# A change to a kernel

A Trainium2 kernel in Tile for eight cores. Each change is traced through the code before it is run; then its result is given, and at the end why.

## The inputs

From the reference program:

~~~python
kernel_name = 'mk_conv_preact_d2_conv_nhwc192_r2_d35baf'
~~~

The reference program's inputs, by name, type and shape, before any split over the cores:

~~~text
x: bfloat16 [2, 128, 128, 96]
L0_conv_w_qkv: bfloat16 [1, 1, 96, 288]
L0_conv_b_qkv: bfloat16 [288]
L0_conv_w_dw: bfloat16 [3, 3, 1, 288]
L0_conv_b_dw: bfloat16 [288]
L0_conv_temperature: bfloat16 [1, 4, 1, 1]
L0_conv_w_out: bfloat16 [1, 1, 96, 96]
L0_conv_b_out: bfloat16 [96]
~~~

## The kernel

This version passes the check below. Parts that the changes do not touch are left out, as marked.

~~~python
import contextlib
import numpy as np
import concourse.bass as bass
from concourse import mybir
from concourse.libnrt import PhysicalAddress, get_dma_mask_from_physical, logical_to_physical_core_id
ET = mybir.EngineType
ALU = mybir.AluOpType
ACTF = mybir.ActivationFunctionType
AX = mybir.AxisListType
BF = mybir.dt.bfloat16
F16 = mybir.dt.float16
F32 = mybir.dt.float32
I32 = mybir.dt.int32
G8 = [list(range(8))]
MAGIC = 192.0
BIG = 1.0e30
def input_shard_spec():
    return {}
def _np_bf(a):
    import ml_dtypes
# ... lines 21 to 31 stand in the diff
    g3 = (ch[:, None] // 3 == ch[None, :] // 3).astype(np.float32) / 49152.0
    hmask = np.where(ch[:, None] // 24 == ch[None, :] // 24, 0.0, -BIG).astype(np.float32)
    blk = np.zeros((128, 128), np.float32)
    for t in range(4):
        blk[32 * t:32 * t + 24, 32 * t:32 * t + 32] = 1.0
    big = np.full((128, 3, 24, 3), BIG, np.float32)
    wgt = np.zeros((128, 3, 24, 3), np.float32)
    dlt = np.zeros((128, 24, 3), np.float32)
    sel = np.zeros((128, 4, 8, 3, 3), np.float32)
    for t in range(4):
        for a in range(24):
            ki, h = divmod(a, 8)
            p = 32 * t + a
            dlt[p, a, :] = 1.0
            sel[p, t, h, ki, :] = 1.0
            for kj in range(3):
                f = h * 9 + ki * 3 + kj
                for b in range(24):
                    ki2, h2 = divmod(b, 8)
                    for kj2 in range(3):
                        f2 = h2 * 9 + ki2 * 3 + kj2
# ... lines 53 to 61 stand in the diff
    for ki in range(3):
        for i in range(126):
            sh[i, ki, i + ki] = 1.0
    row = np.zeros((128, 128 + 384), np.float32)
    row[0, :128] = -MAGIC * cw
    row[0, 128:] = np.tile(cc, 4)
    c["cb"] = _np_bf(np.concatenate([idf, sh.reshape(128, -1), sel.reshape(128, -1), row], axis=1))
    c["cnt"] = np.ascontiguousarray(cw[:, None] * cc[None, :])
    off = np.zeros((1, 36, 8), np.float32)
    for t in range(4):
        for j in range(9):
            for v in range(1, 9):
                f = 8 * j + (8 - v)
                h, k = divmod(f, 9)
                ki, kj = divmod(k, 3)
                off[0, t * 9 + j, v - 1] = ((t * 3 + ki) * 8 + h) * 96 + kj
    io = np.tile(np.arange(1, 9, dtype=np.float32), (1, 36, 1))
    c["off"] = np.concatenate([off, io], axis=0).reshape(1, -1)
    hm = np.zeros((4, 96), np.float32)
    for i in range(96):
        hm[i // 24, i] = 1.0
    c["hm"] = hm
    return c
def _runs(j):
    res = []
    f, end = 8 * j, 8 * j + 8
    while f < end:
        h, k = divmod(f, 9)
        ki, kj = divmod(k, 3)
        left = min(end, 9 * (h + 1)) - f
        if kj == 0 and left >= 3:
            n = left // 3
            res.append((h, ki, n, 0, 3, f - 8 * j))
            f += 3 * n
        else:
            n = min(3 - kj, left)
            res.append((h, ki, 1, kj, n, f - 8 * j))
            f += n
    return res
def kernel(tc, ins, outs):
    nc = tc.nc
    C = _consts()
    cd = {k: nc.inline_tensor(v, name="cst_" + k) for k, v in C.items()}
    x = ins["x"].rearrange("b h w c -> (b h) w c")
    of = outs[0].rearrange("b h w c -> (b h) w c")
    w_qkv = ins["L0_conv_w_qkv"].rearrange("a b c o -> (a b c) o")
    b_qkv = ins["L0_conv_b_qkv"].rearrange("(a o) -> a o", a=1)
    w_dw = ins["L0_conv_w_dw"].rearrange("a b c o -> c (a b o)")
    b_dw = ins["L0_conv_b_dw"].rearrange("(a o) -> a o", a=1)
    temp = ins["L0_conv_temperature"].rearrange("a h b c -> h (a b c)")
    w_out = ins["L0_conv_w_out"].rearrange("a b c o -> (a b c) o")
    b_out = ins["L0_conv_b_out"].rearrange("(a o) -> a o", a=1)
    pid = nc.sync.partition_id()
    pida = nc.scalar.partition_id()
    pidv = nc.vector.partition_id()
    v = nc.vector
    act = nc.scalar
# ... lines 119 to 134 stand in the diff
        gp.dma_start(out=wq[96:97, :], in_=b_qkv)
# ... lines 136 to 197 stand in the diff
            with tc.collective(replica_groups=G8, shared_outs=[gat[:]], sems=1) as cc:
                inc = cc.remote_dma_broadcast_einops(gat[:], pay[:], remote_sem=cc.sems[0], repeat="R p f -> S p R f")
                cc.wait_inc(cc.sems[0], inc, acquire=[gat[:]])
# ... lines 201 to 283 stand in the diff
            v.scalar_tensor_tensor(lg[:], lp[:], rqt[:], hmask, ALU.mult, ALU.add)
            nm = P.tile([96, 1], F32, name="nm")
            v.tensor_reduce(nm[:], lg[:], axis=AX.X, op=ALU.max, negate=True)
            ex = P.tile([96, 96], F32, name="ex")
            ssum = P.tile([96, 1], F32, name="ssum")
            act.activation(ex[:], lg[:], ACTF.Exp, bias=nm[:], scale=1.0, accum_out=ssum[:])
            rs = P.tile([96, 1], F32, name="rs")
# ... lines 291 to 352 stand in the diff
        GA = GS[:].rearrange("p t k h c -> p t (k h) c")
        c8 = P.tile([128, 36], F32, name="c8")
        offi = P.tile([1, 36], I32, name="offi")
        with tc.psum_pool(name="ps_h", bufs=1) as PH:
            bt = PH.tile([128, 24, 5], F32, name="bt")
            et = PH.tile([128, 3, 24, 3], F32, name="et")
            v.memset(bt[:], 0.0)
            v.memset(et[:], 0.0)
            for kj, c_, first, last in ((0, 0, 1, 0), (0, 1, 0, 1), (1, 1, 1, 0), (1, 94, 0, 1), (2, 94, 1, 0), (2, 95, 0, 1)):
                for t in range(4):
                    pe.matmul(et[32 * t:32 * t + 24, kj, :, :], GA[0:126, t, :, c_], GA[0:126, t, :, c_ - kj:c_ - kj + 3],
                              start=bool(first), stop=bool(last), tile_position=(0, 32 * t))
            for c_ in range(2, 94):
                for t in range(4):
                    pe.matmul(bt[32 * t:32 * t + 24, :, :], GA[0:126, t, :, c_], GA[0:126, t, :, c_ - 2:c_ + 3],
                              start=(c_ == 2), stop=(c_ == 93), tile_position=(0, 32 * t))
            gm = P.tile([128, 3, 24, 3], F32, name="gm")
            ets = P.tile([128, 3, 24, 3], F32, name="ets")
            act.copy(ets[:], et[:])
            for kj in range(3):
                v.tensor_tensor(gm[:, kj, :, :], bt[:, :, 2 - kj:5 - kj], ets[:, kj, :, :], ALU.add)
            dg = P.tile([128, 24, 3], F32, name="dg")
            for kj in range(3):
                v.tensor_tensor(dg[:, :, kj], gm[:, kj, :, kj], dlt[:, :, kj], ALU.mult)
            sq = PH.tile([128, 24, 3], F32, name="sq")
            pe.matmul(sq[:].rearrange("p a b -> p (a b)"), blk, dg[:].rearrange("p a b -> p (a b)"), start=True, stop=True)
            D = P.tile([128, 3, 72], F32, name="D")
            v.scalar_tensor_tensor(D[:].rearrange("p a b -> p (a b)"), gm[:].rearrange("p a b c -> p (a b c)"), -2.0,
                                   bigm.rearrange("p a b c -> p (a b c)"), ALU.mult, ALU.add)
            v.tensor_tensor(D[:], D[:], sq[:].rearrange("p a b -> p (a b)").unsqueeze(1).broadcast_to([128, 3, 72]), ALU.add)
            mn = P.tile([128, 3], F32, name="mn")
            v.tensor_reduce(mn[:], D[:], axis=AX.X, op=ALU.min)
            v.tensor_tensor(D[:], D[:], mn[:].unsqueeze(2).broadcast_to([128, 3, 72]), ALU.is_equal)
            v.tensor_tensor(D[:], D[:], wgt.rearrange("p a b c -> p a (b c)"), ALU.mult)
            nn = P.tile([128, 3], BF, name="nn")
            v.tensor_reduce(nn[:], D[:], axis=AX.X, op=ALU.max)
            ns = P.tile([128, 96, 3], BF, name="ns")
            v.tensor_tensor(ns[:], sel, nn[:].unsqueeze(1).broadcast_to([128, 96, 3]), ALU.mult)
            rr = PH.tile([128, 36, 8], F32, name="rr")
            pe.matmul(rr[:].rearrange("p a b -> p (a b)"), onesb[:], ns[:].rearrange("p a b -> p (a b)"), start=True, stop=True)
            um = P.tile([128, 36], F32, name="um")
            v.tensor_reduce(um[:], rr[:], axis=AX.X, op=ALU.min)
            eq = P.tile([1, 36, 8], F32, name="eq")
            v.tensor_tensor(eq[:], offt[:, 1, :, :], um[0:1, :].unsqueeze(2).broadcast_to([1, 36, 8]), ALU.is_equal)
            v.tensor_tensor(eq[:], eq[:], offt[:, 0, :, :], ALU.mult)
            offf = P.tile([1, 36], F32, name="offf")
            v.tensor_reduce(offf[:], eq[:], axis=AX.X, op=ALU.add)
            v.tensor_copy(offi[:], offf[:])
            ec = P.tile([128, 36, 8], F32, name="ec")
            v.tensor_tensor(ec[:], rr[:], um[:].unsqueeze(2).broadcast_to([128, 36, 8]), ALU.is_equal)
            v.tensor_reduce(c8[:], ec[:], axis=AX.X, op=ALU.add)
            v.tensor_scalar(c8[:], c8[:], 0.125, None, ALU.mult)
        land = P.tile([128, 4, 8, 8, 96], BF, name="land")
        GF = GS[:].rearrange("p t k h c -> p (t k h c)")
        mg = P.tile([128, 1], F32, name="mg")
        gp.memset(mg[:], MAGIC - 0.5)
        with tc.sbuf_pool(name="sb3", bufs=2) as P3, tc.sbuf_pool(name="sb4", bufs=6) as P4, tc.psum_pool(name="ps_z", bufs=3) as PZ, contextlib.ExitStack() as ctx:
            cc = ctx.enter_context(tc.collective(replica_groups=G8, shared_outs=[land[:]], sems=4))
            for t in range(4):
                fl = P3.tile([128, 72, 94], BF, name="fl")
                for j in range(9):
                    pr_ = P4.tile([128, 8, 94], F16, name="pr_")
                    ov = v.value_load(offi[0:1, 9 * t + j:9 * t + j + 1], min_val=0, max_val=9216 - 94)
                    mu = GF[0:126, bass.ds(ov, 94)]
                    for (h, ki, nki, kj, nkj, q) in _runs(j):
                        i0 = GS[0:126, t, ki:ki + nki, h, :]
                        oo = pr_[0:126, q:q + nki * nkj, :].rearrange("p (a b) c -> p a b c", a=nki)
                        if nki == 1:
                            ap0 = bass.AP(tensor=i0.tensor, offset=i0.offset + kj, ap=[list(i0.ap[0]), [1, nkj], [1, 94]])
                            v.tensor_tensor(oo[:, 0], ap0, mu.unsqueeze(1).broadcast_to([126, nkj, 94]), ALU.mult)
                        else:
                            ap0 = bass.AP(tensor=i0.tensor, offset=i0.offset + kj, ap=[list(i0.ap[0]), list(i0.ap[1]), [1, nkj], [1, 94]])
                            v.tensor_tensor(oo, ap0, mu.unsqueeze(1).unsqueeze(1).broadcast_to([126, nki, nkj, 94]), ALU.mult)
                    act.activation(fl[0:126, 8 * j:8 * j + 8, :], pr_[0:126, :, :], ACTF.Identity,
                                   bias=mg[0:126, :], scale=c8[0:126, 9 * t + j:9 * t + j + 1])
                res = P3.tile([128, 8, 96], BF, name="res")
                flk = fl[:].rearrange("p (h k) c -> p h k c", k=9)
                for hq in range(2):
                    pz = PZ.tile([128, 4, 96], F32, name="pz")
                    pe.matmul(pz[:].rearrange("p a b -> p (a b)"), cwr, ccr, start=True, stop=False)
                    for k in range(9):
                        ki, kj = divmod(k, 3)
                        pe.matmul(pz[:, :, kj:kj + 94], sh[0:126, ki, :], flk[0:126, 4 * hq:4 * hq + 4, k, :], start=False, stop=(k == 8))
                    v.tensor_tensor(res[:, 4 * hq:4 * hq + 4, :], pz[:], base[:, 8 * t + 4 * hq:8 * t + 4 * hq + 4, :], ALU.add)
                for arm in tc.SwitchCoreId([ET.Pool, ET.SP], n=256):
                    r = arm.logical % 8
                    b0 = arm.logical - r
                    tp = logical_to_physical_core_id(b0, arm.node_id_4)
                    pa = PhysicalAddress.from_phys(tp, node_id=arm.node_id_4)
                    masks = [get_dma_mask_from_physical(logical_to_physical_core_id(b0 + k, arm.node_id_4), tp) for k in range(8)]
# ... lines 443 to 452 left out
~~~

## The check

Each version is built for the chip and then run in the instruction-level simulator with its race detector on. The run must end, and the outputs must be finite and agree with the reference within bounds. A version can fail by a data race, a semaphore race, a deadlock, NaN or inf, wrong values, a read of memory that it has not written, or a refusal by the build. The simulator fills memory that was never written with NaN and refuses most reads of bytes that still belong to an earlier tile. Tile gives a tile its slot at its first write; tiles of one tag take their slots in the order in which the code first writes them, while other ready work may be reordered; a deadlock over slots is found when the kernel is built. The race detector takes semaphore waits and drains, with what follows from them, as order. Queue order serves between TensorE's matmuls and transposes, except in the row-tile case below; on another engine it does not order a compute instruction's write after an earlier compute instruction's read, whatever the distance. It also counts as data races, when nothing orders them, two engines on one PSUM bank and 32-partition quadrant, reads included; two matmuls from different row tiles of one tiling mode into one bank and quadrant; and two Pool instructions in which different Q7 cores both read or both write the same 16 partitions, the cores being counted from each operand's start partition. A wait on an engine's compute instruction covers its earlier compute instructions. Most reads of SBUF or PSUM bytes last written under another tensor's name are refused, padding included.

## Change 1, to the kernel above

~~~diff
--- before.py
+++ after.py
@@ -21,11 +21,16 @@
     return np.ascontiguousarray(a).astype(ml_dtypes.bfloat16)
 def _consts():
     c = {}
-    tab = np.zeros((8, 128, 4), np.float32)
+    tab = np.zeros((8, 128, 8), np.float32)
     for r in range(8):
         tab[r, :, 0] = float(r % 4 != 0)
         tab[r, :, 1] = float(r % 4 != 3)
         tab[r, :, 2] = float(r >= 4)
+        tab[r, :, 3] = -float(r % 4 == 0)
+        tab[r, :, 4] = -float(r % 4 == 3)
+        tab[r, :, 5] = -1.0
+        tab[r, 0, 5] = -float(r % 4 == 0)
+        tab[r, 33, 5] = -float(r % 4 == 3)
     c["tab"] = tab
     idf = np.eye(128, dtype=np.float32)
     ch = np.arange(96)
@@ -53,9 +58,9 @@
                         wgt[p, kj, b, kj2] = 8 - f2 % 8
                         if f // 8 == f2 // 8 and f != f2:
                             big[p, kj, b, kj2] = 0.0
+    c["cf1"] = np.concatenate([idf, np.pad(g3, ((0, 32), (0, 0))), np.pad(hmask, ((0, 32), (0, 0)))], axis=1)
     c["cf"] = np.concatenate([
-        idf, np.pad(g3, ((0, 32), (0, 0))), np.pad(hmask, ((0, 32), (0, 0))), blk,
-        big.reshape(128, -1), wgt.reshape(128, -1), dlt.reshape(128, -1)], axis=1)
+        blk, big.reshape(128, -1), wgt.reshape(128, -1), dlt.reshape(128, -1)], axis=1)
     cw = np.array([min(i, 2, 127 - i) + 1 for i in range(128)], np.float32)
     cc = np.array([min(i, 2, 95 - i) + 1 for i in range(96)], np.float32)
     sh = np.zeros((128, 3, 128), np.float32)
@@ -119,16 +124,21 @@
     pe = nc.tensor
     gp = nc.gpsimd
     with tc.sbuf_pool(name="sb", bufs=1) as P, tc.sbuf_pool(name="sb2", bufs=3) as P2:
-        xs = P.tile([128, 34, 97], BF, name="xs")
+        xs = P.tile([128, 35, 97], BF, name="xs")
+        s1 = P.tile([128, 34, 97], BF, name="s1")
+        s2 = P.tile([128, 34, 97], BF, name="s2")
+        v.memset(xs[:, :, 96:97], 1.0)
         for q in range(4):
             nc.sync.dma_start(out=xs[:, 1 + 8 * q:9 + 8 * q, 0:96],
                               in_=x[bass.ds(pid * 32 + 8 * q, 8), :, :].rearrange("h w c -> w h c"))
-        tabt = P.tile([128, 4], F32, name="tabt")
         cb = P.tile([128, C["cb"].shape[1]], BF, name="cb")
+        cf1 = P.tile([128, 320], F32, name="cf1")
+        tabt = P.tile([128, 8], F32, name="tabt")
+        act.dma_start(out=xs[:, 0:1, 0:96], in_=x[bass.ds((pida * 32 + 255) % 256, 1), :, :].rearrange("h w c -> w h c"))
+        act.dma_start(out=xs[:, 33:35, 0:96], in_=x[bass.ds((pida * 32 + 32) % 256, 2), :, :].rearrange("h w c -> w h c"))
+        act.dma_start(out=tabt[:], in_=cd["tab"][bass.ds(pida, 1), :, :].rearrange("a p f -> (a p) f"))
         act.dma_start(out=cb[:], in_=cd["cb"][:, :])
-        act.dma_start(out=xs[:, 0:1, 0:96], in_=x[bass.ds((pida * 32 + 255) % 256, 1), :, :].rearrange("h w c -> w h c"))
-        act.dma_start(out=xs[:, 33:34, 0:96], in_=x[bass.ds((pida * 32 + 32) % 256, 1), :, :].rearrange("h w c -> w h c"))
-        act.dma_start(out=tabt[:], in_=cd["tab"][bass.ds(pida, 1), :, :].rearrange("a p f -> (a p) f"))
+        act.dma_start(out=cf1[:], in_=cd["cf1"][:, :])
         wq = P.tile([97, 288], BF, name="wq")
         dwb = P.tile([97, 9, 288], BF, name="dwb")
         gp.dma_start(out=wq[0:96, :], in_=w_qkv)
@@ -136,62 +146,73 @@
         gp.dma_start(out=dwb[:].rearrange("p a b -> p (a b)"), in_=w_dw.broadcast_to([97, 2592]))
         bdw = P.tile([97, 288], BF, name="bdw")
         gp.dma_start(out=bdw[96:97, :], in_=b_dw)
-        cf = P.tile([128, C["cf"].shape[1]], F32, name="cf")
-        gp.dma_start(out=cf[:], in_=cd["cf"][:, :])
+        mt = P.tile([97, 96], BF, name="mt")
+        gp.dma_start(out=mt[96:97, :], in_=b_out)
         wo = P.tile([96, 96], BF, name="wo")
         gp.dma_start(out=wo[:], in_=w_out)
-        bo = P.tile([97, 96], BF, name="bo")
-        gp.dma_start(out=bo[96:97, :], in_=b_out)
         tmp4 = P.tile([4, 1], BF, name="tmp4")
         gp.dma_start(out=tmp4[:], in_=temp)
         hm = P.tile([4, 96], F32, name="hm")
         gp.dma_start(out=hm[:], in_=cd["hm"][:, :])
-        cnt = P.tile([128, 96], F32, name="cnt")
-        gp.dma_start(out=cnt[:], in_=cd["cnt"][:, :])
-        offt = P.tile([1, 2, 36, 8], F32, name="offt")
-        gp.dma_start(out=offt[:].rearrange("p a b c -> p (a b c)"), in_=cd["off"][:, :])
-        o = 0
-        idf = cf[:, o:o + 128]; o += 128
-        g3 = cf[0:96, o:o + 96]; o += 96
-        hmask = cf[0:96, o:o + 96]; o += 96
-        blk = cf[:, o:o + 128]; o += 128
-        bigm = cf[:, o:o + 216].rearrange("p (a b c) -> p a b c", a=3, b=24); o += 216
-        wgt = cf[:, o:o + 216].rearrange("p (a b c) -> p a b c", a=3, b=24); o += 216
-        dlt = cf[:, o:o + 72].rearrange("p (b c) -> p b c", b=24); o += 72
+        idf = cf1[:, 0:128]
+        g3 = cf1[0:96, 128:224]
+        hmask = cf1[0:96, 224:320]
         o = 0
         idb = cb[:, o:o + 128]; o += 128
         sh = cb[:, o:o + 384].rearrange("p (a b) -> p a b", a=3); o += 384
         sel = cb[:, o:o + 288].rearrange("p (a b) -> p a b", b=3); o += 288
         cwr = cb[0:1, o:o + 128]; o += 128
         ccr = cb[0:1, o:o + 384]; o += 384
+        mh = P.tile([128, 2], F32, name="mh")
+        gp.memset(mh[:], -0.5)
+        sb1 = P.tile([97, 2], F32, name="sb1")
+        gp.memset(sb1[:, 0:1], 1.0)
+        gp.memset(sb1[:, 1:2], 1.0)
+        gp.memset(s1[96:128, :, :], 0.0)
+        gp.memset(s2[96:128, :, :], 0.0)
+        xT = P.tile([97, 36, 130], BF, name="xT")
+        gp.memset(xT[:, 0:1, :], 0.0)
+        gp.memset(xT[:, 35:36, :], 0.0)
+        gp.memset(xT[:, :, 0:1], 0.0)
+        gp.memset(xT[:, :, 129:130], 0.0)
         ones = P.tile([128, 128], F32, name="ones")
         gp.memset(ones[:], 1.0)
-        mh = P.tile([128, 96], F32, name="mh")
-        gp.memset(mh[:], -0.5)
         onesb = P.tile([128, 128], BF, name="onesb")
         gp.memset(onesb[:], 1.0)
-        gp.memset(xs[:, :, 96:97], 1.0)
-        xT = P.tile([97, 34, 130], BF, name="xT")
-        gp.memset(xT[:, :, 0:1], 0.0)
-        gp.memset(xT[:, :, 129:130], 0.0)
-        sb1 = P.tile([97, 2], F32, name="sb1")
-        gp.memset(sb1[:, 0:1], 1.0)
-        gp.memset(sb1[:, 1:2], 0.0)
+        vS = P.tile([97, 32, 128], BF, name="vS")
+        gp.memset(vS[96:97, :, :], 1.0)
+        x1b = P.tile([128, 32, 97], BF, name="x1b")
+        gp.memset(x1b[:, :, 96:97], 1.0)
         tmf = P.tile([4, 1], F32, name="tmf")
         gp.tensor_copy(tmf[:], tmp4[:])
+        v.tensor_scalar(xs[:, 0:1, :], xs[:, 0:1, :], tabt[:, 0:1], None, ALU.mult)
+        v.tensor_scalar(xs[:, 33:35, :], xs[:, 33:35, :], tabt[:, 1:2], None, ALU.mult)
+        for q in range(4):
+            lo, hi = 8 * q, (8 * q + 8 if q < 3 else 34)
+            nc.sync.dma_start(out=s1[0:127, lo:hi, :], in_=xs[1:128, 1 + lo:1 + hi, :])
+            nc.sync.dma_start(out=s2[0:126, lo:hi, :], in_=xs[2:128, 1 + lo:1 + hi, :])
+        cnt = P.tile([128, 96], F32, name="cnt")
+        gp.dma_start(out=cnt[:], in_=cd["cnt"][:, :])
+        offt = P.tile([1, 2, 36, 8], F32, name="offt")
+        gp.dma_start(out=offt[:].rearrange("p a b c -> p (a b c)"), in_=cd["off"][:, :])
+        cf = P.tile([128, C["cf"].shape[1]], F32, name="cf")
+        gp.dma_start(out=cf[:], in_=cd["cf"][:, :])
+        o = 0
+        blk = cf[:, o:o + 128]; o += 128
+        bigm = cf[:, o:o + 216].rearrange("p (a b c) -> p a b c", a=3, b=24); o += 216
+        wgt = cf[:, o:o + 216].rearrange("p (a b c) -> p a b c", a=3, b=24); o += 216
+        dlt = cf[:, o:o + 72].rearrange("p (b c) -> p b c", b=24); o += 72
         W9 = P.tile([97, 9, 288], BF, name="W9")
         for t3 in range(3):
             v.tensor_tensor(W9[:, 3 * t3:3 * t3 + 3, :], dwb[:, 3 * t3:3 * t3 + 3, :],
                             wq[:].unsqueeze(1).broadcast_to([97, 3, 288]), ALU.mult)
         v.tensor_tensor(W9[96:97, 4, :], W9[96:97, 4, :], bdw[96:97, :], ALU.add)
-        def group_stats(src, h0, ptile, pname):
-            for h in range(32):
-                pe.matmul(ptile, src[:, h0 + h, 0:96], src[:, h0 + h, 0:97], start=(h == 0), stop=(h == 31))
+        Wp = P.tile([97, 9, 288], BF, name="Wp")
         def stats_payload(ptile, name):
             pay = P.tile([96, 2], F32, name=name)
             junk = P.tile([96, 96], F32, name=name + "j")
-            v.tensor_copy(pay[:, 0:1], ptile[:, 96:97])
-            v.scalar_tensor_tensor(junk[:], ptile[:, 0:96], 1.0, idf[0:96, 0:96], ALU.mult, ALU.mult, accum_out=pay[:, 1:2])
+            v.tensor_copy(pay[:, 0:1], ptile[0:96, 96:97])
+            v.scalar_tensor_tensor(junk[:], ptile[0:96, 0:96], 1.0, idf[0:96, 0:96], ALU.mult, ALU.mult, accum_out=pay[:, 1:2])
             return pay
         def exchange(pay, n, name):
             gat = P.tile([96, 8, n], F32, name=name)
@@ -201,83 +222,176 @@
             tot = P.tile([96, n], F32, name=name + "t")
             v.tensor_reduce(tot[:], gat[:, bass.ds((pidv // 4) * 4, 4), :].rearrange("p r f -> p f r"), axis=AX.X, op=ALU.add)
             return tot
-        with tc.psum_pool(name="ps_a", bufs=1) as PA:
-            st1 = PA.tile([96, 97], F32, name="st1")
-            xtp = [PA.tile([97, 8, 128], BF, name=f"xtp{i}") for i in range(4)]
-            xtp.append(PA.tile([97, 2, 128], BF, name="xtp4"))
-            ps_s = PA.tile([96, 2], F32, name="ps_s")
-            tps = PA.tile([96, 1], F32, name="tps")
-            for q in range(4):
-                for hh in range(8):
-                    h = 1 + 8 * q + hh
-                    pe.matmul(st1[:], xs[:, h, 0:96], xs[:, h, 0:97], start=(h == 1), stop=(h == 32))
-                for hh in range(8):
-                    h = 1 + 8 * q + hh
-                    pe.transpose(xtp[q][:, hh, :], xs[:, h, :], idb)
-            pe.transpose(xtp[4][:, 0, :], xs[:, 0, :], idb)
-            pe.transpose(xtp[4][:, 1, :], xs[:, 33, :], idb)
+        def rstd_mean(ps, name, out):
+            mv = P.tile([96, 2], F32, name=name + "mv")
+            v.tensor_copy(mv[:], ps)
+            msq = P.tile([96, 1], F32, name=name + "q")
+            v.tensor_tensor(msq[:], mv[:, 0:1], mv[:, 0:1], ALU.mult)
+            v.scalar_tensor_tensor(msq[:], mv[:, 1:2], 1e-5, msq[:], ALU.add, ALU.subtract)
+            gp.tensor_tensor(out[:, 0:1], msq[:], mh[0:96, 0:1], ALU.pow)
+            return mv
+        HD = [(0, 0), (1, 0), (2, 0), (0, 1), (1, 1), (2, 1), (0, 2), (1, 2), (2, 2), (1, -1), (2, -1), (1, -2), (2, -2)]
+        Ab = P.tile([97, 13, 97], BF, name="Ab")
+        with tc.psum_pool(name="ps_m", bufs=1) as PM:
+            with tc.psum_pool(name="ps_a", bufs=1) as PA:
+                st1 = PA.tile([97, 97], F32, name="st1")
+                A0 = PA.tile([97, 2, 97], F32, name="A0")
+                A1 = PA.tile([97, 3, 97], F32, name="A1")
+                A2 = PA.tile([97, 3, 97], F32, name="A2")
+                Am1 = PA.tile([97, 2, 97], F32, name="Am1")
+                Am2 = PA.tile([97, 2, 97], F32, name="Am2")
+                for h in range(32):
+                    pe.matmul(st1[:], xs[:, 1 + h, :], xs[:, 1 + h, :], start=(h == 0), stop=(h == 31))
+                pay1 = stats_payload(st1, "pay1")
+                act.activation(Ab[:, 0, :], st1[:], ACTF.Copy, scale=0.5)
+                tot1 = exchange(pay1, 2, "gat1")
+                def mA(which, h):
+                    f, l = h == 0, h == 31
+                    if which == 0:
+                        pe.matmul(A0[:], xs[:, 1 + h, :], xs[:, 2 + h:4 + h, :], start=f, stop=l)
+                    elif which == 1:
+                        pe.matmul(A1[:], xs[:, 1 + h, :], s1[:, h:h + 3, :], start=f, stop=l)
+                    elif which == 2:
+                        pe.matmul(A2[:], xs[:, 1 + h, :], s2[:, h:h + 3, :], start=f, stop=l)
+                    elif which == 3:
+                        pe.matmul(Am1[:], s1[:, h, :], xs[:, 2 + h:4 + h, :], start=f, stop=l)
+                    else:
+                        pe.matmul(Am2[:], s2[:, h, :], xs[:, 2 + h:4 + h, :], start=f, stop=l)
+                def tr(i):
+                    n = 8 if i < 4 else 2
+                    m = PM.tile([128, 512], F32, name="m0")
+                    mb_ = m[0:97, :].bitcast(BF).rearrange("p (a b) -> p a b", b=128)
+                    for k in range(n):
+                        src = 1 + 8 * i + k if i < 4 else (0, 33)[k]
+                        pe.transpose(mb_[:, k, :], xs[:, src, :], idb)
+                    if i == 4:
+                        v.tensor_copy(xT[:, 1, 1:129], mb_[:, 0, :])
+                        v.tensor_copy(xT[:, 34, 1:129], mb_[:, 1, :])
+                    elif i % 2 == 0:
+                        act.copy(xT[:, 2 + 8 * i:10 + 8 * i, 1:129], mb_)
+                    else:
+                        v.tensor_copy(xT[:, 2 + 8 * i:10 + 8 * i, 1:129], mb_)
+                Dm = P.tile([97, 97], BF, name="Dm")
+                def gn1():
+                    m = PM.tile([128, 512], F32, name="m1")
+                    pe.matmul(m[0:96, 0:2], g3, tot1[:], start=True, stop=True)
+                    mv = rstd_mean(m[0:96, 0:2], "g1", sb1[0:96, :])
+                    v.tensor_scalar(Dm[:], idf[0:97, 0:97], sb1[:, 0:1], None, ALU.mult)
+                    v.scalar_tensor_tensor(Dm[0:96, 96:97], mv[:, 0:1], -1.0, sb1[0:96, 0:1], ALU.mult, ALU.mult)
+                def wprime(i):
+                    m = PM.tile([128, 512], F32, name="m1")
+                    W9f = W9[:].rearrange("p a b -> p (a b)")
+                    Wpf = Wp[:].rearrange("p a b -> p (a b)")
+                    pe.matmul(m[0:97, 0:432], Dm[:], W9f[:, 432 * i:432 * i + 432], start=True, stop=True)
+                    if i % 2 == 0:
+                        act.copy(Wpf[:, 432 * i:432 * i + 432], m[0:97, 0:432])
+                    else:
+                        v.tensor_copy(Wpf[:, 432 * i:432 * i + 432], m[0:97, 0:432])
+                plan = {0: [lambda: tr(0)], 2: [lambda: tr(1)], 4: [lambda: tr(2)], 6: [lambda: tr(3)], 8: [lambda: tr(4)], 11: [gn1]}
+                for i in range(6):
+                    plan[16 + 2 * i] = [lambda i=i: wprime(i)]
+                plan = {k: f for k, f in plan.items()}
+                for h in range(24):
+                    for f in plan.get(h, []):
+                        f()
+                    for w_ in range(5):
+                        mA(w_, h)
+                for w_ in range(5):
+                    for f in plan.get(24 + w_, []):
+                        f()
+                    for h in range(24, 32):
+                        mA(w_, h)
+                v.tensor_copy(Ab[:, 1:3, :], A0[:])
+                act.copy(Ab[:, 3:6, :], A1[:])
+                v.tensor_copy(Ab[:, 6:9, :], A2[:])
+                act.copy(Ab[:, 9:11, :], Am1[:])
+                v.tensor_copy(Ab[:, 11:13, :], Am2[:])
+                ph = [PM.tile([128, 512], F32, name=f"m{i}") for i in range(2)]
+                for k in range(3):
+                    pe.matmul(ph[0][:, 0:192], xT[:, 2, k:k + 128], Wp[:, 6 + k, 0:192], start=(k == 0), stop=(k == 2))
+                for k in range(3):
+                    pe.matmul(ph[0][:, 192:384], xT[:, 33, k:k + 128], Wp[:, k, 0:192], start=(k == 0), stop=(k == 2))
+                for k in range(3):
+                    pe.matmul(ph[1][0:34, 0:192], xT[:, k:k + 34, 1], Wp[:, 3 * k + 2, 0:192], start=(k == 0), stop=(k == 2))
+                for k in range(3):
+                    pe.matmul(ph[1][0:34, 192:384], xT[:, k:k + 34, 128], Wp[:, 3 * k, 0:192], start=(k == 0), stop=(k == 2))
+            nph = P.tile([128, 4, 192], BF, name="nph")
+            rph = P.tile([128, 4, 288], BF, name="rph")
+            grp = [(ph[0], 0, 128, 3), (ph[0], 192, 128, 4), (ph[1], 0, 34, 5), (ph[1], 192, 34, 5)]
+            for i, (pt, co, n, tcol) in enumerate(grp):
+                v.tensor_scalar(nph[0:n, i, :], pt[0:n, co:co + 192], tabt[0:n, tcol:tcol + 1], None, ALU.mult)
+            for i in range(2):
+                n = (128, 34)[i]
+                pv = ph[i][0:n, 0:384].rearrange("p (a b) -> p a b", b=192)
+                act.copy(rph[0:n, 2 * i:2 * i + 2, 0:96], pv[:, :, 0:96])
+                act.activation(rph[0:n, 2 * i:2 * i + 2, 96:288], pv, ACTF.Copy, scale=0.5)
+            with tc.psum_pool(name="ps_y", bufs=1) as PY:
+                Yp = [PY.tile([97, 2, 192], F32, name=f"yp{i}") for i in range(5)]
+                gk = PY.tile([96, 288], F32, name="gk")
+                Y = P.tile([97, 9, 192], BF, name="Y")
+                for t9 in range(9):
+                    ty, tx = divmod(t9, 3)
+                    use = [(i, (ty - dy) * 3 + tx - dx) for i, (dy, dx) in enumerate(HD)
+                           if 0 <= ty - dy < 3 and 0 <= tx - dx < 3]
+                    for n_, (i, tp) in enumerate(use):
+                        pe.matmul(Yp[t9 // 2][:, t9 % 2, :], Ab[:, i, :], Wp[:, tp, 0:192], start=(n_ == 0), stop=(n_ == len(use) - 1))
+                    if t9 % 2 == 1 or t9 == 8:
+                        b_ = t9 // 2
+                        w_ = 2 if t9 % 2 else 1
+                        if b_ % 2 == 0:
+                            act.copy(Y[:, 2 * b_:2 * b_ + w_, :], Yp[b_][:, 0:w_, :])
+                        else:
+                            v.tensor_copy(Y[:, 2 * b_:2 * b_ + w_, :], Yp[b_][:, 0:w_, :])
+                for i, (pt, co, n, tcol) in enumerate(grp):
+                    pe.matmul(gk[:, 0:192].rearrange("p (a b) -> p a b", b=96), nph[0:n, i, 96:192],
+                              rph[0:n, i, :].rearrange("p (a b) -> p a b", b=96)[:, 0:3:2, :], start=(i == 0), stop=False)
+                for t9 in range(9):
+                    pe.matmul(gk[:, 0:192], Wp[:, t9, 96:192], Y[:, t9, :], start=False, stop=False)
+                    pe.matmul(gk[:, 0:96], Y[:, t9, 96:192], Wp[:, t9, 0:96], start=False, stop=(t9 == 8))
+                for i, (pt, co, n, tcol) in enumerate(grp):
+                    pe.matmul(gk[:, 192:288], nph[0:n, i, 0:96], rph[0:n, i, 96:192], start=(i == 0), stop=False)
+                for t9 in range(9):
+                    pe.matmul(gk[:, 192:288], Wp[:, t9, 0:96], Y[:, t9, 0:96], start=False, stop=(t9 == 8))
+                pay2 = P.tile([96, 98], F32, name="pay2")
+                junk2 = P.tile([96, 96], F32, name="junk2")
+                act.copy(pay2[:, 0:96], gk[:, 0:96])
+                v.scalar_tensor_tensor(junk2[:], gk[:, 96:192], 1.0, idf[0:96, 0:96], ALU.mult, ALU.mult, accum_out=pay2[:, 96:97])
+                v.scalar_tensor_tensor(junk2[:], gk[:, 192:288], 1.0, idf[0:96, 0:96], ALU.mult, ALU.mult, accum_out=pay2[:, 97:98])
+        tot2 = exchange(pay2, 98, "gat2")
+        x1 = P.tile([128, 32, 96], F32, name="x1")
+        with tc.psum_pool(name="ps_d", bufs=1) as PD, tc.psum_pool(name="ps_v", bufs=3) as PV, tc.psum_pool(name="ps_o", bufs=2) as PO:
+            def vblock(b):
+                pv = PV.tile([96, 512], F32, name="pv")
+                for t9 in range(9):
+                    ky, kx = divmod(t9, 3)
+                    pe.matmul(pv[:].rearrange("p (a b) -> p a b", b=128), Wp[:, t9, 192:288],
+                              xT[:, 4 * b + ky + 1:4 * b + ky + 5, kx:kx + 128], start=(t9 == 0), stop=(t9 == 8))
+                act.copy(vS[0:96, 4 * b:4 * b + 4, :], pv[:].rearrange("p (a b) -> p a b", b=128))
+            st2 = PD.tile([96, 97], F32, name="st2")
+            def oproj(b):
+                po = PO.tile([128, 4, 96], F32, name="po")
+                for i in range(4):
+                    pe.matmul(po[:, i, :], vS[:, 4 * b + i, :], mt[:], start=True, stop=True)
+                v.tensor_tensor(x1[:, 4 * b:4 * b + 4, :], po[:], xs[:, 1 + 4 * b:5 + 4 * b, 0:96], ALU.add)
+                act.copy(x1b[:, 4 * b:4 * b + 4, 0:96], x1[:, 4 * b:4 * b + 4, :])
+            def ostat(b):
+                for i in range(4):
+                    r = 4 * b + i
+                    pe.matmul(st2[:], x1b[:, r, 0:96], x1b[:, r, :], start=(r == 0), stop=(r == 31))
+            vblock(0)
+            vblock(1)
+            tps = PD.tile([96, 1], F32, name="tps")
             pe.matmul(tps[:], hm[:], tmf[:], start=True, stop=True)
             t96 = P.tile([96, 1], F32, name="t96")
             v.tensor_copy(t96[:], tps[:])
-            pay1 = stats_payload(st1, "pay1")
-            tot1 = exchange(pay1, 2, "gat1")
-            pe.matmul(ps_s[:], g3, tot1[:], start=True, stop=True)
-            mv = P.tile([96, 2], F32, name="mv")
-            v.tensor_copy(mv[:], ps_s[:])
-            msq = P.tile([96, 1], F32, name="msq")
-            v.tensor_tensor(msq[:], mv[:, 0:1], mv[:, 0:1], ALU.mult)
-            v.tensor_tensor(msq[:], mv[:, 1:2], msq[:], ALU.subtract)
-            v.tensor_scalar(msq[:], msq[:], 1e-5, None, ALU.add)
-            gp.tensor_tensor(sb1[0:96, 0:1], msq[:], mh[0:96, 0:1], ALU.pow)
-            v.scalar_tensor_tensor(sb1[0:96, 1:2], mv[:, 0:1], -1.0, sb1[0:96, 0:1], ALU.mult, ALU.mult)
-            sbt = P.tile([97, 2, 2], F32, name="sbt")
-            v.tensor_scalar(sbt[:, 0, :], sb1[:], tabt[0:97, 0:1], None, ALU.mult)
-            v.tensor_scalar(sbt[:, 1, :], sb1[:], tabt[0:97, 1:2], None, ALU.mult)
-            v.tensor_scalar(xT[:, 0, 1:129], xtp[4][:, 0, :], sbt[:, 0, 0:1], sbt[:, 0, 1:2], ALU.mult, ALU.add)
-            for q in range(4):
-                if q % 2 == 0:
-                    act.activation(xT[:, 1 + 8 * q:9 + 8 * q, 1:129], xtp[q][:], ACTF.Identity, bias=sb1[:, 1:2], scale=sb1[:, 0:1])
-                else:
-                    v.tensor_scalar(xT[:, 1 + 8 * q:9 + 8 * q, 1:129], xtp[q][:], sb1[:, 0:1], sb1[:, 1:2], ALU.mult, ALU.add)
-            v.tensor_scalar(xT[:, 33, 1:129], xtp[4][:, 1, :], sbt[:, 1, 0:1], sbt[:, 1, 1:2], ALU.mult, ALU.add)
-        with tc.psum_pool(name="ps_g", bufs=1) as PG, tc.psum_pool(name="ps_c", bufs=3) as PC:
-            gk = PG.tile([96, 192], F32, name="gk")
-            gq = PG.tile([96, 96], F32, name="gq")
-            wvp = PG.tile([96, 9, 98], BF, name="wvp")
-            for t9 in range(9):
-                pe.transpose(wvp[:, t9, 0:97], W9[:, t9, 192:288], idb[0:97, 0:97])
-            wvT = P.tile([96, 9, 97], BF, name="wvT")
-            act.copy(wvT[:], wvp[:, :, 0:97])
-            for rp in range(16):
-                pc = PC.tile([128, 2, 192], F32, name="pc")
-                for i in range(2):
-                    r = 2 * rp + i
-                    for t9 in range(9):
-                        ky, kx = divmod(t9, 3)
-                        pe.matmul(pc[:, i, :], xT[:, r + ky, kx:kx + 128], W9[:, t9, 0:192], start=(t9 == 0), stop=(t9 == 8))
-                qk = P2.tile([128, 2, 192], BF, name="qk")
-                if rp % 2 == 0:
-                    act.copy(qk[:], pc[:])
-                else:
-                    v.tensor_copy(qk[:], pc[:])
-                for i in range(2):
-                    r = 2 * rp + i
-                    pe.matmul(gk[:], qk[:, i, 96:192], qk[:, i, :], start=(r == 0), stop=(r == 31))
-                    pe.matmul(gq[:], qk[:, i, 0:96], qk[:, i, 0:96], start=(r == 0), stop=(r == 31))
-            pay2 = P.tile([96, 98], F32, name="pay2")
-            junk2 = P.tile([96, 96], F32, name="junk2")
-            act.copy(pay2[:, 0:96], gk[:, 0:96])
-            v.scalar_tensor_tensor(junk2[:], gk[:, 96:192], 1.0, idf[0:96, 0:96], ALU.mult, ALU.mult, accum_out=pay2[:, 96:97])
-            v.scalar_tensor_tensor(junk2[:], gq[:], 1.0, idf[0:96, 0:96], ALU.mult, ALU.mult, accum_out=pay2[:, 97:98])
-        tot2 = exchange(pay2, 98, "gat2")
-        with tc.psum_pool(name="ps_d", bufs=1) as PD:
             rn = P.tile([96, 2], F32, name="rn")
-            v.tensor_scalar(rn[:], tot2[:, 96:98], 1e-24, None, ALU.max)
+            v.tensor_scalar(rn[:], tot2[:, 96:98], 2.0, 1e-24, ALU.mult, ALU.max)
             gp.tensor_tensor(rn[:], rn[:], mh[0:96, 0:2], ALU.pow)
             rqt = P.tile([96, 1], F32, name="rqt")
             v.tensor_tensor(rqt[:], rn[:, 1:2], t96[:], ALU.mult)
             dk = P.tile([96, 96], F32, name="dk")
             v.tensor_scalar(dk[:], idf[0:96, 0:96], rn[:, 0:1], None, ALU.mult)
+            vblock(2)
             lp = PD.tile([96, 96], F32, name="lp")
             pe.matmul(lp[:], tot2[:, 0:96], dk[:], start=True, stop=True)
             lg = P.tile([96, 96], F32, name="lg")
@@ -291,62 +405,55 @@
             v.reciprocal(rs[:], ssum[:])
             pr = P.tile([96, 96], BF, name="pr")
             v.tensor_scalar(pr[:], ex[:], rs[:], None, ALU.mult)
-            mtp = PD.tile([96, 96], F32, name="mtp")
+            vblock(3)
+            vblock(4)
+            mtp = PD.tile([96, 96], F32, name="lp")
             pe.matmul(mtp[:], pr[:], wo[:], start=True, stop=True)
-            mt = P.tile([96, 96], BF, name="mt")
-            v.tensor_copy(mt[:], mtp[:])
-            w2a = PD.tile([97, 5, 96], F32, name="w2a")
-            w2b = PD.tile([97, 4, 96], F32, name="w2b")
-            for t9 in range(9):
-                dst = w2a[:, t9, :] if t9 < 5 else w2b[:, t9 - 5, :]
-                pe.matmul(dst, wvT[:, t9, :], mt[:], start=True, stop=True)
-            W2 = P.tile([97, 9, 96], BF, name="W2")
-            v.tensor_copy(W2[:, 0:5, :], w2a[:])
-            act.copy(W2[:, 5:9, :], w2b[:])
-            v.tensor_tensor(W2[96:97, 4, :], w2a[96:97, 4, :], bo[96:97, :], ALU.add)
-        x1 = P.tile([128, 32, 96], F32, name="x1")
-        x1b = P.tile([128, 32, 97], BF, name="x1b")
-        gp.memset(x1b[:, :, 96:97], 1.0)
-        with tc.psum_pool(name="ps_e", bufs=1) as PE_, tc.psum_pool(name="ps_o", bufs=3) as PO:
-            st2 = PE_.tile([96, 97], F32, name="st2")
-            for rq in range(8):
-                po = PO.tile([128, 4, 96], F32, name="po")
-                for i in range(4):
-                    r = 4 * rq + i
-                    for t9 in range(9):
-                        ky, kx = divmod(t9, 3)
-                        pe.matmul(po[:, i, :], xT[:, r + ky, kx:kx + 128], W2[:, t9, :], start=(t9 == 0), stop=(t9 == 8))
-                v.tensor_tensor(x1[:, 4 * rq:4 * rq + 4, :], po[:], xs[:, 1 + 4 * rq:5 + 4 * rq, 0:96], ALU.add)
-                act.copy(x1b[:, 4 * rq:4 * rq + 4, 0:96], x1[:, 4 * rq:4 * rq + 4, :])
-                for i in range(4):
-                    r = 4 * rq + i
-                    pe.matmul(st2[:], x1b[:, r, 0:96], x1b[:, r, :], start=(r == 0), stop=(r == 31))
+            v.tensor_copy(mt[0:96, :], mtp[:])
+            vblock(5)
+            oproj(0)
+            oproj(1)
+            oproj(2)
+            vblock(6)
+            ostat(0)
+            ostat(1)
+            ostat(2)
+            oproj(3)
+            oproj(4)
+            vblock(7)
+            oproj(5)
+            oproj(6)
+            for b in range(3, 6):
+                ostat(b)
+            oproj(7)
+            ostat(6)
+            ostat(7)
             pay3 = stats_payload(st2, "pay3")
         tot3 = exchange(pay3, 2, "gat3")
         GS = P.tile([128, 4, 3, 8, 96], F16, name="GS")
+        base = P.tile([128, 32, 96], F32, name="base")
         with tc.psum_pool(name="ps_f", bufs=1) as PF:
+            gps = PF.tile([96, 2], F32, name="gps")
+            pe.matmul(gps[:], g3, tot3[:], start=True, stop=True)
+            rm = P.tile([96, 2], F32, name="rm")
+            mv3 = rstd_mean(gps[:], "g3", rm)
+            v.tensor_tensor(rm[:, 1:2], mv3[:, 0:1], rm[:, 0:1], ALU.mult)
             rh = P.tile([96, 2, 96], F32, name="rh")
-            v.tensor_scalar(rh[:, 0, :], g3, tot3[:, 0:1], None, ALU.mult)
-            v.tensor_scalar(rh[:, 1, :], g3, tot3[:, 1:2], None, ALU.mult)
+            v.tensor_scalar(rh[:, 0, :], idf[0:96, 0:96], rm[:, 0:1], None, ALU.mult)
+            v.tensor_scalar(rh[:, 1, :], idf[0:96, 0:96], rm[:, 1:2], None, ALU.mult)
             mb = PF.tile([128, 2, 96], F32, name="mb")
             pe.matmul(mb[:].rearrange("p a b -> p (a b)"), ones[0:96, :], rh[:].rearrange("p a b -> p (a b)"), start=True, stop=True)
             mbs = P.tile([128, 2, 96], F32, name="mbs")
             v.tensor_copy(mbs[:], mb[:])
-            R = P.tile([128, 96], F32, name="R")
-            v.tensor_tensor(R[:], mbs[:, 0, :], mbs[:, 0, :], ALU.mult)
-            v.tensor_tensor(R[:], mbs[:, 1, :], R[:], ALU.subtract)
-            v.tensor_scalar(R[:], R[:], 1e-5, None, ALU.add)
-            gp.tensor_tensor(R[:], R[:], mh[:], ALU.pow)
             cntb = P.tile([128, 96], F32, name="cntb")
             gp.tensor_scalar(cntb[:], cnt[:], tabt[:, 2:3], None, ALU.mult)
-            for t in range(4):
+            for t in (3, 0, 1, 2):
                 e = v if t < 3 else gp
                 gt = P2.tile([128, 8, 96], F32, name="gt")
-                e.tensor_tensor(gt[:], x1[:, 8 * t:8 * t + 8, :], mbs[:, 0, :].unsqueeze(1).broadcast_to([128, 8, 96]), ALU.subtract)
-                e.tensor_tensor(GS[:, t, 0, :, :], gt[:], R[:].unsqueeze(1).broadcast_to([128, 8, 96]), ALU.mult)
+                e.tensor_tensor(gt[:], x1[:, 8 * t:8 * t + 8, :], mbs[:, 0, :].unsqueeze(1).broadcast_to([128, 8, 96]), ALU.mult)
+                e.tensor_tensor(GS[:, t, 0, :, :], gt[:], mbs[:, 1, :].unsqueeze(1).broadcast_to([128, 8, 96]), ALU.subtract)
                 nc.sync.dma_start(out=GS[0:127, t, 1, :, :], in_=GS[1:128, t, 0, :, :])
                 act.dma_start(out=GS[0:126, t, 2, :, :], in_=GS[2:128, t, 0, :, :])
-            base = P.tile([128, 32, 96], F32, name="base")
             for t in range(4):
                 gp.tensor_tensor(base[:, 8 * t:8 * t + 8, :], GS[:, t, 0, :, :], cntb[:].unsqueeze(1).broadcast_to([128, 8, 96]), ALU.mult)
                 gp.tensor_tensor(base[:, 8 * t:8 * t + 8, :], base[:, 8 * t:8 * t + 8, :], x1[:, 8 * t:8 * t + 8, :], ALU.add)
~~~

### Trace

1. The hunks, in order.
 - `_consts`: `tab` grows to 8 columns, with ring weights in 3, 4 and 5. `cf` is split into `cf1` (320 columns) and `cf` (632).
 - Loads: `xs` has 35 rows. New `s1` and `s2` are column-shifted copies filled by SBUF-to-SBUF DMA. The column of ones moves to VectorE, and the halos are masked in place.
 - Constants: `xT` has 36 rows. `vS`, `x1b` and `Wp` are allocated early, and `mt` takes `b_out` in row 96.
 - Statistics: correlation tiles `st1, A0, A1, A2, Am1, Am2` (pool `ps_a`) with `m0`, `m1` (pool `ps_m`), then `Dm`, `Ab`, `nph`, `rph`, `Y`, `Yp`, `gk`.
 - Output: `vblock`, `oproj`, `ostat` over pools `ps_d`, `ps_v`, `ps_o`; `lp` and `mtp` share a tag.
 - Norm: `rm` replaces `R`; `base` is allocated earlier; the `t` order becomes 3, 0, 1, 2.

2. Halo bounds. Core 7 loads `bass.ds((pida * 32 + 32) % 256, 2)` from row 0, so rows 0 and 1 are in range. Core 6 loads 224 and 225. `xs[:, 33:35, :]` is multiplied by `tabt[:, 1:2]`, which is 0 for r = 3 and 7, and this zeroes the ones column there too. For q=3, `lo, hi` are 24 and 34, so `xs` rows 25..34 are read; 35 rows exist. This closes.

3. Are all bytes of `s1` and `s2` written? The DMA fills partitions 0..126 of `s1` and 0..125 of `s2`. `gp.memset(s1[96:128, :, :], 0.0)` and its twin leave the tails 0, and the DMA comes later in code on the same tile. Column 96 comes from `v.memset(xs[:, :, 96:97], 1.0)`. At h=31, `s1[:, 31:34, :]` ends at row 33, the last one. This closes.

4. `xT` rows 0 and 35 are memset, 2..33 come from `tr(0..3)`, and 1 and 34 from `tr(4)`. `tr(0)` writes eight 128-column bf16 transposes, 2048 bytes, one bank. The pairs are aligned words. `tr(4)` reads only slots 0 and 1. `vblock(7)` with ky=2 reads rows 31..34, and `xT[:, k:k + 34, 1]` at k=2 reads 2..35. All are written.

5. PSUM banks. `ps_m` has 2 tags and `ps_a` has 6: 8 banks. `ps_y` holds five `yp` and `gk`, again 6 beside `ps_m`. Last, `ps_d` holds `st2`, `tps`, `lp` (3), `ps_v` 3 and `ps_o` 2: 8. `A1` is 3·97·4 = 1164 bytes; `pv` is 2048. This fits exactly, and `mtp` reusing `name="lp"` is what makes it fit: distinct tags add up.

6. Does a later `start` spoil a sum? Each A tile owns a bank. In `ph[0]`, columns 0:192 finish before the second start. In `gk`, ring terms start columns 0:192, then the `Wp`/`Y` terms add to them. The start on 192:288 clears the bank's bits, but 0:192 gets no more matmuls, and the Trainium skill's PSUM page says bits and not data are cleared. Columns 96:192 end without a `stop` of their own, but the last matmul on `gk[:, 0:96]`, in the same bank, has `stop=True`; the same page says `last_mm` acts as 0x0. This closes.

7. The algebra. With d=(dy,dx), `Ab` slots 1:3, 3:6, 6:9, 9:11, 11:13 match `HD`. `tp = t9 - d` selects the first tap. Slot 0 is halved, and `gk[:, 0:96]` adds both orientations. The k and q diagonals are half sums, restored by `2.0` in `rn`. Ring rows use `Wp[:, 6 + k]` at the top and `Wp[:, k]` at the bottom. Ring columns use taps 3k+2 and 3k, and `tab[r, 0, 5]` and `tab[r, 33, 5]` keep corners only at image ends. `Dm` folds scale into 96 rows and the mean into row 96, with `sb1` at 1 there. No wrong term is seen; bf16 rounding of `Ab` and `Wp` is small in relative terms.

8. Slots over time. `m0` serves `tr(0..4)` and then `ph[0]`; `m1` serves `gn1`, `wprime(0..5)`, `ph[1]`; each earlier tile is drained before the next. `lp` is read into `lg` before `mtp` is written. `oproj(0..2)` uses two `po` slots, freed by the VectorE add. No cycle appears. GpSimd's new operands are all SBUF.

9. SBUF space: does the growth fit? All of `sb`, `sb2`, `sb3`, `sb4` are open together in the last loop. Bytes per partition follow.
 - `xs` 6790, `s1` 6596, `s2` 6596, `cb` 2624, `cf1` 1280, `tabt` 32, `wq` 576, `dwb` 5184, `bdw` 576, `mt` and `wo` 384, `tmp4`, `hm`, `mh`, `sb1` 402: running 31040.
 - `xT` 9360, `ones` and `onesb` 768, `vS` 8192, `x1b` 6208, `tmf` 4, `cnt` 384, `offt` 2304, `cf` 2528, `W9` and `Wp` 10368: 71156.
 - `Ab` 2522, `Dm` 194, `nph` 1536, `rph` 2304, `Y` 3456, first statistics 476, `pay2` and `junk2` 776, `gat2` and its sum 3528: 85948.
 - `x1` 12288, softmax tiles 1372, third statistics 464, `GS` 18432, `base` 12288, norm tiles 1940: 132732.
 - `c8`, `offi` 288, matching tiles 6066, `land` 49152, `mg` 4: 188242.
 - `gt` 3·3072 = 9216, `fl` 2·13536 = 27072, `res` 3072, `pr_` 6·1504 = 9024: 236626.

10. The SBUF page of the Trainium skill gives 224 KiB (229376) per partition, about 208 KiB (212992) usable after the DMA scratch. The total exceeds the usable figure by 23634 bytes and even the physical one by 7250.

11. Check against the passing code. Added: `s1`, `s2` 13192, `vS` 8192, `Wp` 5184, `Y` 3456, `Ab` 2522, `rph` 2304, `nph` 1536, and about 920 more, near 37300. Removed: `qk` 2304, `wvT` 1746, `W2` 1728, `R`, most of `mh`, `bo` and small ones, near 6750. The old total is therefore near 206000, under 212992, so the count agrees with a kernel that fitted.

12. Could dead tiles give their bytes to other names? `s1`, `s2` and `Wp` are dead before `land`, but each has its own name in a `bufs=1` pool that stays open. Slots are shared per tag, and no tag here pairs a dead large tile with a later one. If the allocator did reuse bytes across tags, the space fault would vanish; that is the remaining doubt.

13. Weighing. Ranges, bank sums, accumulation order and algebra close. The one fault is SBUF space, met at build time on every schedule, before any simulation. The forecast is a refusal for lack of space, when the pools of the last loop are placed beside the enlarged `sb`.

Verdict before the run: the build refuses it (chance of passing: 25 in 100).

### Result

The version was refused by the build.

~~~text
ValueError: Not enough space for pool "sb3" with 29.4375 kb per partition, max_allocated=0 in MemoryType.SB. There was 14.21875 kb per partition left
Pool allocated at kernel.py:562
~~~

## Trying a fix

Steps 9 and 10 found it: the message's 29.4375 kb is `fl` plus `res`; with `pr_` at 8.8125 against 14.21875 left, 24.03125 kb are missing. Dead early tiles need a pool that closes. Separately, the Pool memsets starting at partition 96 move to VectorE.

~~~diff
--- before.py
+++ after.py
@@ -124,8 +124,9 @@
     pe = nc.tensor
     gp = nc.gpsimd
-    with tc.sbuf_pool(name="sb", bufs=1) as P, tc.sbuf_pool(name="sb2", bufs=3) as P2:
+    with tc.sbuf_pool(name="sb", bufs=1) as P, tc.sbuf_pool(name="sb2", bufs=3) as P2, contextlib.ExitStack() as early:
+        E = early.enter_context(tc.sbuf_pool(name="sbe", bufs=1))
         xs = P.tile([128, 35, 97], BF, name="xs")
-        s1 = P.tile([128, 34, 97], BF, name="s1")
-        s2 = P.tile([128, 34, 97], BF, name="s2")
+        s1 = E.tile([128, 34, 97], BF, name="s1")
+        s2 = E.tile([128, 34, 97], BF, name="s2")
         v.memset(xs[:, :, 96:97], 1.0)
         for q in range(4):
@@ -141,5 +142,5 @@
         act.dma_start(out=cf1[:], in_=cd["cf1"][:, :])
         wq = P.tile([97, 288], BF, name="wq")
-        dwb = P.tile([97, 9, 288], BF, name="dwb")
+        dwb = E.tile([97, 9, 288], BF, name="dwb")
         gp.dma_start(out=wq[0:96, :], in_=w_qkv)
         gp.dma_start(out=wq[96:97, :], in_=b_qkv)
@@ -169,6 +170,6 @@
         gp.memset(sb1[:, 0:1], 1.0)
         gp.memset(sb1[:, 1:2], 1.0)
-        gp.memset(s1[96:128, :, :], 0.0)
-        gp.memset(s2[96:128, :, :], 0.0)
+        v.memset(s1[96:128, :, :], 0.0)
+        v.memset(s2[96:128, :, :], 0.0)
         xT = P.tile([97, 36, 130], BF, name="xT")
         gp.memset(xT[:, 0:1, :], 0.0)
@@ -181,5 +182,5 @@
         gp.memset(onesb[:], 1.0)
         vS = P.tile([97, 32, 128], BF, name="vS")
-        gp.memset(vS[96:97, :, :], 1.0)
+        v.memset(vS[96:97, :, :], 1.0)
         x1b = P.tile([128, 32, 97], BF, name="x1b")
         gp.memset(x1b[:, :, 96:97], 1.0)
@@ -203,5 +204,5 @@
         wgt = cf[:, o:o + 216].rearrange("p (a b c) -> p a b c", a=3, b=24); o += 216
         dlt = cf[:, o:o + 72].rearrange("p (b c) -> p b c", b=24); o += 72
-        W9 = P.tile([97, 9, 288], BF, name="W9")
+        W9 = E.tile([97, 9, 288], BF, name="W9")
         for t3 in range(3):
             v.tensor_tensor(W9[:, 3 * t3:3 * t3 + 3, :], dwb[:, 3 * t3:3 * t3 + 3, :],
@@ -232,5 +233,5 @@
             return mv
         HD = [(0, 0), (1, 0), (2, 0), (0, 1), (1, 1), (2, 1), (0, 2), (1, 2), (2, 2), (1, -1), (2, -1), (1, -2), (2, -2)]
-        Ab = P.tile([97, 13, 97], BF, name="Ab")
+        Ab = E.tile([97, 13, 97], BF, name="Ab")
         with tc.psum_pool(name="ps_m", bufs=1) as PM:
             with tc.psum_pool(name="ps_a", bufs=1) as PA:
@@ -316,6 +317,6 @@
                 for k in range(3):
                     pe.matmul(ph[1][0:34, 192:384], xT[:, k:k + 34, 128], Wp[:, 3 * k, 0:192], start=(k == 0), stop=(k == 2))
-            nph = P.tile([128, 4, 192], BF, name="nph")
-            rph = P.tile([128, 4, 288], BF, name="rph")
+            nph = E.tile([128, 4, 192], BF, name="nph")
+            rph = E.tile([128, 4, 288], BF, name="rph")
             grp = [(ph[0], 0, 128, 3), (ph[0], 192, 128, 4), (ph[1], 0, 34, 5), (ph[1], 192, 34, 5)]
             for i, (pt, co, n, tcol) in enumerate(grp):
@@ -329,5 +330,5 @@
                 Yp = [PY.tile([97, 2, 192], F32, name=f"yp{i}") for i in range(5)]
                 gk = PY.tile([96, 288], F32, name="gk")
-                Y = P.tile([97, 9, 192], BF, name="Y")
+                Y = E.tile([97, 9, 192], BF, name="Y")
                 for t9 in range(9):
                     ty, tx = divmod(t9, 3)
@@ -358,4 +359,5 @@
                 v.scalar_tensor_tensor(junk2[:], gk[:, 96:192], 1.0, idf[0:96, 0:96], ALU.mult, ALU.mult, accum_out=pay2[:, 96:97])
                 v.scalar_tensor_tensor(junk2[:], gk[:, 192:288], 1.0, idf[0:96, 0:96], ALU.mult, ALU.mult, accum_out=pay2[:, 97:98])
+        early.close()
         tot2 = exchange(pay2, 98, "gat2")
         x1 = P.tile([128, 32, 96], F32, name="x1")
~~~

The closed pool returns about 33378 bytes against 24608 missing, so `sb3` and `sb4` fit. All its tiles are last used before `tot2`; `Wp` and `xT`, needed by `vblock`, stay in `P`. Moving the partition-96 memsets to VectorE leaves every Pool compute operand starting at partition 0. The remaining risks are the order in which pools close and any race or numeric fault that the refusal hid. Chance of passing: 77 in 100.

The patched version passed the check.

The check confirms the space cure: 33378 bytes leave `P` for a pool closed before the late tiles, against 24608 missing. The patched version was not run on a chip. It gives up three Pool memsets. The cores are counted from the operand's start, so a memset that starts at partition 96 writes that partition with core 0, while `xT`'s memsets write it with core 6. The check counts that as a race, when nothing orders the two, although the tiles share no bytes. The build refused change 1 before any simulation, and the moves have no part in the space cure. A pool closed after `oproj(7)`, the last reader of `vS`, could free `vS`, `Wp` and `xT` too.

## Why change 1 failed

The deciding rule is that, without `offset=`, Tile shares slots only among tiles of one tag, and here the `bufs=1` pool `sb` holds one slot for each name until it closes; closing an inner scope frees none of them. The message shows the space that was left, and the Trainium skill's SBUF page gives the usable size. Before the change, fewer early tiles stayed in `sb` beside `land`, and the last pools still fitted.

On a chip. The build refuses this version, so no program exists and nothing reaches a chip.

The trace in hindsight. The forecast was right. Steps 9 and 10 decided it. From the message the shortage with `sb4` is 24608 bytes, so the hand sum of 23634 is 974 bytes low, likely slot padding. The refusal settles the doubt of step 12: bytes of dead tiles in `sb` are not reused under other names while the pool is open. The patched version passed once such tiles sat in a pool that closes. The sum of step 11, near 206000 for the kernel before the change, agrees with its having fitted.

To carry over. When a change adds large early-phase tiles to a `bufs=1` pool that stays open to the end, add up every name in it plus the pools open beside it in bytes against about 208 KiB per partition. Tiles already dead still count until their pool closes.
